# Layer-norm application moved from VectorE and GpSimd to ScalarE, with earlier token scatter and earlier slot-row prefetch

A Trainium2 kernel in raw Bass, reviewed for correctness before it was run.

## The reference

~~~python
import numpy as np
import jax
import jax.numpy as jnp
def _softmax(x, axis=-1):
    return jax.nn.softmax(x, axis=axis)
def _gelu(x):
    return jax.nn.gelu(x, approximate=True)
def _silu(x):
    return jax.nn.silu(x)
def _sigmoid(x):
    return jax.nn.sigmoid(x)
def _layernorm(x, axis=-1, eps=1e-05):
    m = jnp.mean(x, axis=axis, keepdims=True)
    v = jnp.var(x, axis=axis, keepdims=True)
    return (x - m) / jnp.sqrt(v + eps)
def _scatter_add(tgt, idx, src, axis=0):
    return tgt.at[idx].add(src)
def _segment_sum(src, seg, n):
    return jax.ops.segment_sum(src, seg, n)
kernel_name = 'mk_prb_d1_jaxref_r8_b80a78'
def setup_inputs(seed: int=0):
    np.random.seed(seed)
    _w = jnp.asarray
    def _L0_attn_setup():
        import jax, jax.numpy as jnp
        import numpy as np
        B, N, D_IN, D_OUT = (4, 256, 128, 128)
        key = jax.random.key(seed)
        k = jax.random.split(key, 6)
        x = jax.random.normal(k[0], (B, N, D_IN), dtype=jnp.float32)
        sc_in = 1.0 / np.sqrt(D_IN)
        sc_out = 1.0 / np.sqrt(D_OUT)
        W_spin = jax.random.uniform(k[1], (D_OUT, D_IN), jnp.float32, -sc_in, sc_in)
        b_spin = jax.random.uniform(k[2], (D_OUT,), jnp.float32, -sc_in, sc_in)
        W_global = jax.random.uniform(k[3], (D_OUT, D_OUT), jnp.float32, -sc_out, sc_out)
        W_J = jax.random.uniform(k[4], (D_OUT, D_OUT), jnp.float32, -sc_out, sc_out)
        beta = jnp.ones((1,), dtype=jnp.float32)
        return {'x': x, 'W_spin': W_spin, 'b_spin': b_spin, 'W_global': W_global, 'W_J': W_J, 'beta': beta}
    _L0_attn_in = _L0_attn_setup()
    def _L0_ffn_setup():
        import jax, jax.numpy as jnp
        import numpy as np
        B, S, H = (1, 128, 128)
        E = 128
        NEXP = 16
        TOPK = 2
        ALPHA = 1.702
        LIMIT = 7.0
        def _moe_forward(x, Wg, bg, Wgu, bgu, Wd, bd):
            b, s, h = x.shape
            xt = x.reshape(-1, h)
            logits = xt @ Wg.T + bg
            top_vals, top_idx = jax.lax.top_k(logits, TOPK)
            rw = jax.nn.softmax(top_vals.astype(jnp.float32), axis=-1).astype(xt.dtype)
            onehot = jax.nn.one_hot(top_idx, NEXP, dtype=xt.dtype)
            cw = jnp.einsum('tk,tke->te', rw, onehot)
            gu = jnp.einsum('th,ehf->tef', xt, Wgu) + bgu[None]
            gate = gu[..., ::2]
            up = gu[..., 1::2]
            gate = jnp.minimum(gate, LIMIT)
            up = jnp.clip(up, -LIMIT, LIMIT)
            glu = gate * jax.nn.sigmoid(gate * ALPHA)
            gated = (up + 1.0) * glu
            out_e = jnp.einsum('tef,efh->teh', gated, Wd) + bd[None]
            out = jnp.einsum('teh,te->th', out_e, cw)
            return out.reshape(b, s, h)
        key = jax.random.key(seed)
        ks = jax.random.split(key, 8)
        hidden_states = jax.random.normal(ks[0], (B, S, H), dtype=jnp.float32)
        Wg = jax.random.normal(ks[1], (NEXP, H), dtype=jnp.float32) / np.sqrt(H)
        bg = jax.random.normal(ks[2], (NEXP,), dtype=jnp.float32) * 0.01
        Wgu = jax.random.normal(ks[3], (NEXP, H, 2 * E), dtype=jnp.float32) / np.sqrt(H)
        bgu = jax.random.normal(ks[4], (NEXP, 2 * E), dtype=jnp.float32) * 0.01
        Wd = jax.random.normal(ks[5], (NEXP, E, H), dtype=jnp.float32) / np.sqrt(E)
        bd = jax.random.normal(ks[6], (NEXP, H), dtype=jnp.float32) * 0.01
        return {'hidden_states': hidden_states, 'Wg': Wg, 'bg': bg, 'Wgu': Wgu, 'bgu': bgu, 'Wd': Wd, 'bd': bd}
    _L0_ffn_in = _L0_ffn_setup()
    _d = {'L0_attn_x': _L0_attn_in['x'], 'L0_attn_W_spin': _L0_attn_in['W_spin'], 'L0_attn_b_spin': _L0_attn_in['b_spin'], 'L0_attn_W_global': _L0_attn_in['W_global'], 'L0_attn_W_J': _L0_attn_in['W_J'], 'L0_attn_beta': _L0_attn_in['beta'], 'L0_ffn_Wg': _L0_ffn_in['Wg'], 'L0_ffn_bg': _L0_ffn_in['bg'], 'L0_ffn_Wgu': _L0_ffn_in['Wgu'], 'L0_ffn_bgu': _L0_ffn_in['bgu'], 'L0_ffn_Wd': _L0_ffn_in['Wd'], 'L0_ffn_bd': _L0_ffn_in['bd']}
    _x0 = _d['L0_attn_x']
    _d['L0_attn_x'] = jax.random.normal(jax.random.fold_in(jax.random.key(seed), 1), (2, 2048, 128), dtype=_x0.dtype)
    del _x0
    return _d
def reference(L0_attn_x, L0_attn_W_spin, L0_attn_b_spin, L0_attn_W_global, L0_attn_W_J, L0_attn_beta, L0_ffn_Wg, L0_ffn_bg, L0_ffn_Wgu, L0_ffn_bgu, L0_ffn_Wd, L0_ffn_bd):
    def _L0_attn_ref(x, W_spin, b_spin, W_global, W_J, beta):
        import jax, jax.numpy as jnp
        import numpy as np
        B, N, D_IN, D_OUT = (4, 256, 128, 128)
        s = jnp.einsum('bni,oi->bno', x, W_spin) + b_spin
        mean_field = jnp.mean(s, axis=1, keepdims=True)
        global_influence = jnp.einsum('bmd,od->bmo', mean_field, W_global)
        energy_fields = jnp.einsum('bnd,od->bno', s, W_J)
        scale = 1.0 / jnp.sqrt(jnp.float32(s.shape[2]))
        scores = jnp.einsum('bnd,bmd->bnm', energy_fields, s) * scale
        affinities = jax.nn.softmax(scores, axis=-1)
        local_field = jnp.einsum('bnm,bmd->bnd', affinities, s)
        return jnp.tanh(beta * (s + global_influence + local_field))
    def _L0_ffn_ref(hidden_states, Wg, bg, Wgu, bgu, Wd, bd):
        import jax, jax.numpy as jnp
        import numpy as np
        B, S, H = (1, 128, 128)
        E = 128
        NEXP = 16
        TOPK = 2
        ALPHA = 1.702
        LIMIT = 7.0
        def _moe_forward(x, Wg, bg, Wgu, bgu, Wd, bd):
            b, s, h = x.shape
            xt = x.reshape(-1, h)
            logits = xt @ Wg.T + bg
            top_vals, top_idx = jax.lax.top_k(logits, TOPK)
            rw = jax.nn.softmax(top_vals.astype(jnp.float32), axis=-1).astype(xt.dtype)
            onehot = jax.nn.one_hot(top_idx, NEXP, dtype=xt.dtype)
            cw = jnp.einsum('tk,tke->te', rw, onehot)
            gu = jnp.einsum('th,ehf->tef', xt, Wgu) + bgu[None]
            gate = gu[..., ::2]
            up = gu[..., 1::2]
            gate = jnp.minimum(gate, LIMIT)
            up = jnp.clip(up, -LIMIT, LIMIT)
            glu = gate * jax.nn.sigmoid(gate * ALPHA)
            gated = (up + 1.0) * glu
            out_e = jnp.einsum('tef,efh->teh', gated, Wd) + bd[None]
            out = jnp.einsum('teh,te->th', out_e, cw)
            return out.reshape(b, s, h)
        return _moe_forward(hidden_states, Wg, bg, Wgu, bgu, Wd, bd)
    x = L0_attn_x
    xn = _layernorm(x, axis=-1)
    x = x + _L0_attn_ref(xn, L0_attn_W_spin, L0_attn_b_spin, L0_attn_W_global, L0_attn_W_J, L0_attn_beta) + _L0_ffn_ref(xn, L0_ffn_Wg, L0_ffn_bg, L0_ffn_Wgu, L0_ffn_bgu, L0_ffn_Wd, L0_ffn_bd)
    return x
_drawn_inputs = setup_inputs
def setup_inputs(seed=0):
    import zlib
    import numpy as np
    out = dict(_drawn_inputs(seed))
    spreads = {}
    factors = {'L0_attn_W_global': 2.949, 'L0_attn_W_J': 5.979, 'L0_ffn_bgu': 8.0, 'L0_ffn_bd': 8.0}
    for name, (base, spread) in spreads.items():
        noise = np.random.default_rng([zlib.crc32(name.encode()), seed]).standard_normal(out[name].shape)
        drawn = base * np.exp(spread * noise) if base else spread * noise
        out[name] = jnp.asarray(drawn.astype(out[name].dtype))
    for name, factor in factors.items():
        out[name] = (out[name] * factor).astype(out[name].dtype)
    return out
~~~

## The kernel before

This version passed the check below.

Parts that the change does not touch are left out, as marked.

~~~python
from contextlib import ExitStack
import concourse.bass as bass
from concourse import mybir
F32 = mybir.dt.float32
F32R = mybir.dt.float32r
BF16 = mybir.dt.bfloat16
U32 = mybir.dt.uint32
I32 = mybir.dt.int32
ALU = mybir.AluOpType
ACT = mybir.ActivationFunctionType
AX = mybir.AxisListType
P = 128
EPS = 1e-5
LIMIT = 7.0
ALPHA = 1.702
def build(nc, x, W_spin, b_spin, W_global, W_J, beta, Wg, bg, Wgu, bgu, Wd, bd, out):
    NB, N, D = x.shape
    NE, _, F2 = Wgu.shape
    F = F2 // 2
    assert D == P and F == P and N % 512 == 0
    TB = N // P
    NT = NB * TB
    CB = TB // 4
    NCH = NT // 4
    NP = TB // 2
    NSLOT_TILES = 2 * NT + NE
    NG = NSLOT_TILES // 4
    WC = F2 + D
    SCALE = 1.0 / float(D) ** 0.5
    BIG = 3.0e38
    ROUTED_BY = 5
    SCATTER_STEP = 6
    assert NSLOT_TILES % 8 == 0 and NB == 2 and NE * NT == 512
    x_v = x.rearrange("b (p t) d -> b p t d", p=P)
    out_v = out.rearrange("b (p t) d -> b p t d", p=P)
    slots_x = nc.dram_tensor("slots_x", [NSLOT_TILES * P, D], F32, kind="Internal").ap()
    slots_y = nc.dram_tensor("slots_y", [NSLOT_TILES * P, D], F32, kind="Internal").ap()
    part = nc.dram_tensor("part", [P, TB, D], F32, kind="Internal").ap()
    bias_parts = nc.dram_tensor("bias_parts", [2, NE, WC], F32, kind="Internal").ap()
    slots_x_v = slots_x.rearrange("(s p) d -> p s d", p=P)
    slots_y_v = slots_y.rearrange("(s p) d -> p s d", p=P)
    with ExitStack() as ctx:
        def sb(name, shape, dt=F32):
            return ctx.enter_context(nc.sbuf_tensor(name, shape, dt))
        def ps(name, shape):
            return ctx.enter_context(nc.psum_tensor(name, shape, F32))
        def sem(name):
            return ctx.enter_context(nc.semaphore(name))
# ... lines 49 to 68 left out
        wspTh, wspTl = sb("wspTh", [P, P], F32R), sb("wspTl", [P, P], F32R)
        wjTh, wjTl = sb("wjTh", [P, P], F32R), sb("wjTl", [P, P], F32R)
        wglT = sb("wglT", [P, P])
        wgT2 = sb("wgT2", [P, 2 * NE], F32R)
        wgTh, wgTl = wgT2[:, 0:NE], wgT2[:, NE:2 * NE]
        gb = sb("gb", [P, D])
        bspin = sb("bspin", [P, 1])
        betac = sb("betac", [P, 1])
        bgr = sb("bgr", [P, NE])
        stats = sb("stats", [P, NT, 6])
        mv = sb("mv", [P, NT, 2])
        rstd = sb("rstd", [P, NT])
        epsc = sb("epsc", [P, 1])
        msum = sb("msum", [P, CB + 1])
        mx4 = sb("mx4", [P, 2, 4])
        nmax = sb("nmax", [P, 2])
        dn = sb("dn", [P, NT, 4])
        den = sb("den", [P, 2])
        rden = sb("rden", [P, 2])
        iot = sb("iot", [P, NSLOT_TILES], I32)
        w12 = sb("w12", [P, 2, NT])
        posu = sb("posu", [P, 2, NT], U32)
        lst = sb("lst", [1, 3, NSLOT_TILES])
        eidf, etmp, iotf = (lst[:, k] for k in range(3))
        ends = sb("ends", [P, NE])
# ... lines 94 to 104 left out
        MASK = bufs[6].rearrange("p (e t) -> p e t", e=NE)
# ... lines 106 to 110 left out
        S = ps("S", [P, 4, 512])
        T = ps("T", [P, 2, 512])
        O = ps("O", [P, 512])
        M = ps("M", [P, 512])
        ld_x = [sem(f"ld_x{c}") for c in range(NCH)]
        ld_w, ld_b = sem("ld_w"), sem("ld_b")
        ld_gu, ld_d = sem("ld_gu"), sem("ld_d")
        consts = sem("consts")
        route_consts = sem("route_consts")
        zeroed = sem("zeroed")
        dchain = sem("dchain")
        rstd_in, rstd_mid = sem("rstd_in"), sem("rstd_mid")
        rstd_ready = sem("rstd_ready")
        xn_ready = [sem("xn_ready0"), sem("xn_ready1")]
        wt_turned, wt_hi, wt_done = sem("wt_turned"), sem("wt_hi"), sem("wt_done")
        t_fill, t_hi, t_lo = sem("t_fill"), sem("t_hi"), sem("t_lo")
        m_fill, m_hi, m_lo = sem("m_fill"), sem("m_hi"), sem("m_lo")
        xT_used = sem("xT_used")
        log_done = sem("log_done")
        mean_ready, g_done, g_ready = sem("mean_ready"), sem("g_done"), sem("g_ready")
        dlt, exp_dlt = sem("dlt"), sem("exp_dlt")
        echain, eid_ready = sem("echain"), sem("eid_ready")
        log_out = sem("log_out")
        oh_ready, rank_fill, rank_out, routed = sem("oh_ready"), sem("rank_fill"), sem("rank_out"), sem("routed")
        w_hi, w_lo = sem("w_hi"), sem("w_lo")
        b_adj, b_hi, b_lo = sem("b_adj"), sem("b_hi"), sem("b_lo")
# ... lines 137 to 152 left out
        gu_done, gate_ready, up_ready, au_ready = sem("gu_done"), sem("gate_ready"), sem("up_ready"), sem("au_ready")
        th_ready, ga_ready, y_done, y_ready = sem("th_ready"), sem("ga_ready"), sem("y_done"), sem("y_ready")
        T_PRO = [0, 0]
        n = NCH + CB
        T_ATT = [n, 0]
        n += 4 * TB
        T_PRO[1] = n
        n += 2 * CB
        T_MOE = n
        n += 2 * NG
        T_ATT[1] = n
        M_PRO = [0, CB]
        def tiles_T(n):
            return T[:, n % 2].rearrange("p (a b) -> p a b", a=4)
        def bc(ap, shape, at):
            return ap.unsqueeze(at).broadcast_to(shape)
        block = ctx.enter_context(nc.Block())
        @block.sync
        def _(sp):
            with nc.allow_non_contiguous_dma(reason="small vectors"):
                def load_x(c):
                    b, t = c // CB, 4 * (c % CB)
                    sp.dma_start(xn[:, 4 * c:4 * c + 4], x_v[b][:, t:t + 4]).then_inc(ld_x[c], 16)
                load_x(0)
                load_x(1)
                sp.dma_start(w4_st[:, 0], W_spin).then_inc(ld_w, 16)
# ... lines 179 to 202 left out
                sp.dma_start(wb[0:2].bitcast(F32), bias_parts).then_inc(b_in, 16)
                sp.wait_ge(zeroed, 16)
                for k in range(NP):
                    if k:
                        sp.wait_ge(xb_out, k * 16)
                    sp.dma_start(xb[:], x_v[0][:, 2 * k:2 * k + 2]).then_inc(xb_in, 16)
                    sp.wait_ge(fin_ready, k + 1)
                    sp.dma_start(part[:, 2 * k:2 * k + 2], xb[:]).then_inc(xb_out, 16)
                sp.wait_ge(scat, 16 * 2 * NT)
                for u in range(2):
                    sp.dma_start(xy[:, u], slots_x_v[:, 4 * u:4 * u + 4]).then_inc(xg_in[u], 16)
                for g in range(NG + 2):
                    if 2 <= g + 2 < NG:
                        sp.wait_ge(gu_done, g + 1)
                        sp.dma_start(xy[:, g % 2], slots_x_v[:, 4 * g + 8:4 * g + 12]).then_inc(xg_in[g % 2], 16)
                    if g >= 2:
                        sp.wait_ge(y_ready, g - 1)
                        sp.dma_start(slots_y_v[:, 4 * g - 8:4 * g - 4], xy[:, 2 + g % 2]).then_inc(y_out[g % 2], 16)
                for k in range(NP):
                    sp.wait_ge(xb_out, k * 16 + NP * 16)
                    sp.dma_start(xb[:], x_v[1][:, 2 * k:2 * k + 2]).then_inc(xb_in, 16)
                    if k:
                        sp.wait_ge(rb_out, k * 16)
                    sp.dma_start(rb[:], part[:, 2 * k:2 * k + 2]).then_inc(rb_in, 16)
                    sp.wait_ge(rb_ready, k + 1)
                    sp.dma_start(out_v[0][:, 2 * k:2 * k + 2], rb[:]).then_inc(rb_out, 16)
# ... lines 229 to 233 left out
        def _(pool):
            nc.gpsimd.memset(xb[:], 0.0).then_inc(consts, 1)
            nc.gpsimd.memset(ident[:], 0.0).then_inc(consts, 1)
            nc.gpsimd.memset(tri[:], 1.0).then_inc(consts, 1)
            nc.gpsimd.memset(onesb[:], 1.0).then_inc(consts, 1)
            nc.gpsimd.iota(iot[:], [[1, NSLOT_TILES]], base=0, channel_multiplier=0).then_inc(consts, 1)
            nc.gpsimd.memset(epsc[:], EPS).then_inc(consts, 1)
            nc.gpsimd.memset(onesr[:].bitcast(F32), 1.0).then_inc(consts, 1)
            pool.wait_ge(consts, 7)
            nc.gpsimd.affine_select(out=ident[:], in_=ident[:], compare_op=ALU.not_equal, fill=1.0, base=0,
                                    pattern=[[-1, P]], channel_multiplier=1).then_inc(consts, 1)
            nc.gpsimd.affine_select(out=tri[:], in_=tri[:], compare_op=ALU.is_gt, fill=0.0, base=0,
                                    pattern=[[1, P]], channel_multiplier=-1).then_inc(consts, 1)
            nc.gpsimd.memset(MASK, 1.0).then_inc(route_consts, 1)
            nc.gpsimd.tensor_scalar(rev, iot[:, 0:NE], -1.0, float(NE), ALU.mult, ALU.add).then_inc(route_consts, 1)
            nc.gpsimd.tensor_scalar(j128, iot[:, 0:NT], float(P), None, ALU.mult).then_inc(route_consts, 1)
            pool.wait_ge(route_consts, 1)
            nc.gpsimd.memset(MASK[:, :, 0:1], 0.0).then_inc(route_consts, 1)
            for c in range(CB):
                pool.wait_ge(rstd_ready, c + 1)
                for t in range(TB + 4 * c, TB + 4 * c + 4):
                    ins = nc.gpsimd.tensor_scalar(xn[:, t], xn[:, t], mv[:, t, 0:1], rstd[:, t:t + 1],
                                                  ALU.subtract, ALU.mult)
                ins.then_inc(xn_ready[1], 1)
            nc.gpsimd.memset(wb[:].bitcast(F32), 0.0).then_inc(wb_clear, 1)
            pool.wait_ge(ld_d, 16)
            pool.wait_ge(ld_gu, 16)
            def cut_weights(k):
                part = slice(k * NE // 4, (k + 1) * NE // 4)
                nc.gpsimd.tensor_copy(wh[:, part], wl[:, part].bitcast(F32)).then_inc(w_hi, 1)
                pool.wait_ge(w_hi, k + 1)
                nc.gpsimd.tensor_tensor(wl[:, part], wl[:, part].bitcast(F32), wh[:, part].bitcast(F32),
                                        ALU.subtract).then_inc(w_lo, 1)
            def fin(g):
                pool.wait_ge(tanh_ready, g + 1)
                if g < NP:
                    pool.wait_ge(xb_in, 16 * (g + 1))
                else:
                    pool.wait_ge(base_ready, g + 1 - NP)
                nc.gpsimd.tensor_tensor(xb[:], xb[:], sg[:], ALU.add).then_inc(fin_ready, 1)
            def sg_step(g):
                k = g % NP
                if g:
                    pool.wait_ge(fin_ready, g)
                if k == 0:
                    pool.wait_ge(t_lo, T_PRO[g // NP] + (NCH + CB if g == 0 else 2 * CB))
                    pool.wait_ge(g_ready, g // NP + 1)
                nc.gpsimd.tensor_tensor(sg[:], sh[:, 2 * k:2 * k + 2].bitcast(F32), sl[:, 2 * k:2 * k + 2].bitcast(F32),
                                        ALU.add).then_inc(sg_half, 1)
                pool.wait_ge(sg_half, g + 1)
                nc.gpsimd.tensor_tensor(sg[:], sg[:], bc(gb[:], [P, 2, D], 1), ALU.add).then_inc(sg_ready, 1)
            def scatter(first, last):
                for t in range(first, last):
                    for c in range(2):
                        pool.indirect_dma_start(slots_x, bass.IndirectOffsetOnAxis(ap=posu[:, c, t:t + 1], axis=0),
                                                xn[:, t], None).then_inc(scat, 16)
            for k in range(NP):
                if k:
# ... lines 292 to 295 left out
                if k == ROUTED_BY:
                    pool.wait_ge(zeroed, 16)
                    pool.wait_ge(routed, 1)
                if k >= ROUTED_BY:
                    scatter(SCATTER_STEP * (k - ROUTED_BY), SCATTER_STEP * (k - ROUTED_BY + 1))
            fin(NP - 1)
            scatter(SCATTER_STEP * (NP - ROUTED_BY), NT)
            nc.gpsimd.tensor_copy(iotf, iot[0:1, :]).then_inc(echain, 1)
            for e in range(NE - 1):
                pool.wait_ge(echain, max(1, 2 * e))
                nc.gpsimd.tensor_scalar(etmp if e else eidf, iotf, ends[0:1, e:e + 1], None, ALU.is_ge).then_inc(echain, 1)
                if e:
                    pool.wait_ge(echain, 2 * e + 1)
                    nc.gpsimd.tensor_tensor(eidf, eidf, etmp, ALU.add).then_inc(echain, 1)
            four = eidf.rearrange("o (g a) -> o g a", a=4)
            packed = iotf[:, 0:NG]
            n_e = 2 * NE - 2
            pool.wait_ge(echain, n_e)
            nc.gpsimd.tensor_copy(packed, four[:, :, 3]).then_inc(echain, 1)
            for a in (2, 1, 0):
                pool.wait_ge(echain, n_e + 1)
                nc.gpsimd.tensor_scalar(packed, packed, float(NE), None, ALU.mult).then_inc(echain, 1)
                pool.wait_ge(echain, n_e + 2)
                nc.gpsimd.tensor_tensor(packed, packed, four[:, :, a], ALU.add).then_inc(echain, 1)
                n_e += 2
            pool.wait_ge(echain, n_e + 1)
            nc.gpsimd.tensor_copy(eid[:], packed).then_inc(eid_ready, 1)
            with pool.Fori(0, NG // 2) as j:
                for u in range(2):
                    pool.wait_ge(up_ready, 2 * j + u + 1)
                    pool.wait_ge(gate_ready, 2 * j + u + 1)
                    nc.gpsimd.tensor_tensor(gu_sb[:, u, 1], gu_sb[:, u, 1], gu_sb[:, u, 0], ALU.mult).then_inc(au_ready, 1)
            pool.wait_ge(y_out[0], 16 * (NG // 2))
            pool.wait_ge(y_out[1], 16 * (NG // 2))
            for k in range(NP):
                if k:
                    fin(NP + k - 1)
                sg_step(NP + k)
                for side, (g_sem, t0) in enumerate(((gat_a, 2 * k), (gat_b, TB + 2 * k))):
                    if k:
                        pool.wait_ge(rb_ready if side == 0 else base_ready, k)
                    for t in range(2):
                        for c in range(2):
# ... lines 339 to 343 left out
        def _(pe):
# ... lines 345 to 351 left out
            def turn(n, tile, parity, ready=None):
                t_free(n)
                for a in range(4):
                    m = nc.tensor.transpose(T[:, parity, a * P:(a + 1) * P], tile(a), ident[:])
                m.then_inc(t_fill, 1)
            pe.wait_ge(consts, 9)
            pe.wait_ge(ld_w, 112)
            for a in range(3):
                nc.tensor.transpose(S[:, 0, a * P:(a + 1) * P], w4_st[:, a], ident[:])
            nc.tensor.transpose(S[:, 0, 3 * P:3 * P + NE], w4_st[0:NE, 3], ident[0:NE, 0:NE]).then_inc(wt_turned, 1)
            def spin(c, m):
                xh, xl = xT[c % 4]
                if m:
                    pe.wait_ge(m_lo, m)
                three(M[:], wspTh[:], wspTl[:], flat(xh), flat(xl)).then_inc(m_fill, 1)
            def flat(ap):
                return ap.rearrange("p a b -> p (a b)")
            def turn_tokens(b, c, n):
                pe.wait_ge(xn_ready[b], c + 1)
                turn(n, lambda a: xn[:, b * TB + 4 * c + a], n % 2)
            turn_tokens(0, 0, 0)
            turn_tokens(0, 1, 1)
            pe.wait_ge(wt_done, 1)
            for c in range(NCH):
                pe.wait_ge(t_lo, c + 1)
                if c < CB:
                    spin(c, c)
                if c + 2 < NCH:
                    turn_tokens((c + 2) // CB, (c + 2) % CB, c + 2)
                xh, xl = xT[c % 4]
                for a in range(4):
# ... lines 383 to 386 left out
            def s_rows(b, n0):
                for c in range(CB):
# ... lines 389 to 391 left out
                    for a in range(4):
                        o = T[:, n % 2, a * P:(a + 1) * P]
                        nc.tensor.matmul(o, sTh[:, (4 * c + a) * P:(4 * c + a + 1) * P], identr[:], start=True, stop=False)
                        m = nc.tensor.matmul(o, sTl[:, (4 * c + a) * P:(4 * c + a + 1) * P], identr[:], start=False, stop=True)
                    m.then_inc(t_fill, 1)
            def global_row(b):
                pe.wait_ge(mean_ready, b + 1)
# ... lines 399 to 414 left out
            def turn_prob(q, half, n, j):
                t_free(n + j)
                pe.wait_ge(exp_done, 4 * q + j + 1)
                for a in range(4):
                    m = nc.tensor.transpose(T[:, j % 2, a * P:(a + 1) * P],
                                            prob[:, half, (4 * j + a) * P:(4 * j + a + 1) * P], ident[:])
                m.then_inc(t_fill, 1)
            def stage(q, half, n):
                for j in range(4):
# ... lines 424 to 436 left out
            def attention(b):
# ... lines 438 to 440 left out
                else:
                    pe.wait_ge(up_ready, NG)
                pe.wait_ge(e_lo, g0 + 1)
                for j in range(4):
# ... lines 445 to 481 left out
            turn_tokens(1, 0, T_PRO[1])
            turn_tokens(1, 1, T_PRO[1] + 1)
            for c in range(CB):
                pe.wait_ge(t_lo, T_PRO[1] + c + 1)
                spin(c, M_PRO[1] + c)
                if c + 2 < CB:
                    turn_tokens(1, c + 2, T_PRO[1] + c + 2)
            s_rows(1, T_PRO[1] + CB)
            global_row(1)
            def turn_slots(n, u, bank, count):
                pe.wait_ge(xg_in[u], count)
                turn(n, lambda a: xy[:, u, a], bank)
            def rows_fill(g):
                return T_MOE + (g if isinstance(g, int) and g < 2 else 2 * g - 2)
            def gated_fill(g):
                return T_MOE + 2 * g + (2 if isinstance(g, int) and g >= NG - 2 else 3) - (1 if isinstance(g, int) and g == NG - 1 else 0)
            def experts_of(g):
                four = nc.values_load(eid[0:1, bass.ds(g, 1)], engines=(mybir.EngineType.PE,), min_val=0,
                                      max_val=NE ** 4 - 1,
                                      skip_runtime_bounds_check_because="four experts of the chip's own list")
                return [((four >> (4 * a)) & (NE - 1)) * WC for a in range(4)]
            def gate_up(g, u, n):
                experts = experts_of(g)
                pe.wait_ge(t_lo, n + 1)
                if not (isinstance(g, int) and g < 2):
                    pe.wait_ge(up_ready, g - 1)
                xh, xl = xT[u]
                for a, e in enumerate(experts):
# ... lines 510 to 512 left out
                    m = three(o, xh[:, a], xl[:, a], wh2[:, cols], wl2[:, cols], start=False)
                m.then_inc(gu_done, 1)
            def turn_gated(g, u, n, bank):
                pe.wait_ge(ga_ready, g + 1)
# ... lines 517 to 554 left out
            down(NG - 1, 1, gated_fill(NG - 1))
            pe.wait_ge(y_ready, NG)
            energy(0)
            attention(1)
        @block.scalar
        def _(act):
            def hi(n, parity, dst, src=None):
                act.wait_ge(t_fill, n + 1)
                nc.scalar.activation(dst, T[:, parity].rearrange("p (a b) -> p a b", a=4), ACT.Copy).then_inc(t_hi, 1)
            act.wait_ge(consts, 9)
            nc.scalar.activation(identr[:], ident[:], ACT.Copy).then_inc(wt_hi, 1)
            def deviation(c):
                act.wait_ge(rstd_in, c + 1)
                nc.scalar.activation(rstd[:, 4 * c:4 * c + 4], mv[:, 4 * c:4 * c + 4, 1], ACT.Sqrt,
                                     bias=epsc[:]).then_inc(rstd_mid, 1)
            for c in range(CB):
                deviation(c)
            act.wait_ge(wt_turned, 1)
            nc.scalar.activation(wspTh[:], S[:, 0, 0:P], ACT.Copy).then_inc(wt_hi, 1)
            nc.scalar.activation(wjTh[:], S[:, 0, P:2 * P], ACT.Copy).then_inc(wt_hi, 1)
            nc.scalar.activation(wglT[:], S[:, 0, 2 * P:3 * P], ACT.Copy).then_inc(wt_hi, 1)
            nc.scalar.activation(wgTh, S[:, 0, 3 * P:3 * P + NE], ACT.Copy).then_inc(wt_hi, 1)
            def spin_hi(b, c):
                act.wait_ge(m_fill, M_PRO[b] + c + 1)
                nc.scalar.activation(sTh[:, 512 * c:512 * c + 512], M[:], ACT.Identity, bias=bspin[:],
                                     accum_out=msum[:, c:c + 1]).then_inc(m_hi, 1)
            def tokens_hi(c, n):
                if 4 <= n < NCH:
                    act.wait_ge(log_done, n - 3)
                hi(n, n % 2, xT[c % 4][0])
            def rows_of_s(b, n0):
                for c in range(CB):
                    hi(n0 + c, c % 2, sh[:, 4 * c:4 * c + 4])
            tokens_hi(0, 0)
            tokens_hi(1, 1)
            for c in range(NCH):
                if c < CB:
                    spin_hi(0, c)
                if c + 2 < NCH:
                    tokens_hi(c + 2, c + 2)
                if c < CB:
                    deviation(CB + c)
                if c == 1:
                    act.wait_ge(b_adj, 1)
                    nc.scalar.activation(b_hl[0], b_ad, ACT.Copy).then_inc(b_hi, 1)
            def energy_hi(g):
                act.wait_ge(e_fill, g + 1)
                nc.scalar.activation(eTh[:], M[:, 0:2 * P], ACT.Copy, scale=SCALE).then_inc(e_hi, 1)
            def expo(q, half, j):
                nc.scalar.activation(prob[:, half, 512 * j:512 * j + 512], S[:, j], ACT.Exp, bias=nmax[:, half:half + 1],
                                     accum_out=dn2[:, bass.ds(4 * q + j, 1)]).then_inc(exp_done, 1)
            def prob_hi(n, half, j):
                hi(n + j, j % 2, pTh[:, 4 * j:4 * j + 4, half * P:(half + 1) * P])
            def stage(q, half, n):
# ... lines 609 to 613 left out
            def out_T(g):
                act.wait_ge(pv_done, g + 1)
                nc.scalar.activation(oT[:], O[:, 0:2 * P], ACT.Copy).then_inc(oT_ready, 1)
            def tanh_step(g):
                act.wait_ge(pre_ready, g + 1)
                nc.scalar.activation(sg[:], sg[:], ACT.Tanh, scale=betac[:]).then_inc(tanh_ready, 1)
            def attention(b):
                q0, g0, n0 = b * TB, b * NP, T_ATT[b]
                if b == 0:
                    act.wait_ge(log_done, NCH)
                    act.wait_ge(b_out, 32)
                if b == 0:
                    global_copy(0)
                act.wait_ge(max_ready, q0 + 1)
                expo(q0, 0, 0)
                stage(q0, 0, n0)
                energy_hi(g0 + 1)
                act.wait_ge(max_ready, q0 + 2)
                expo(q0 + 1, 1, 0)
                def pair(i, first=False, last=False):
                    stage(q0 + 2 * i + 1, 1, n0 + 8 * i + 4)
                    if not first:
                        tanh_step(g0 + i - 1)
                    act.wait_ge(max_ready, q0 + 2 * i + 3)
                    for j in range(4):
                        expo(q0 + 2 * i + 2, 0, j)
                    if b == 0 and isinstance(i, int) and i == 2:
                        act.wait_ge(dlt, 1)
                        nc.scalar.activation(mk[:, 5], mk[:, 4], ACT.Exp).then_inc(exp_dlt, 1)
                    for j in range(3):
                        prob_hi(n0 + 8 * i + 8, 0, j)
                    act.wait_ge(max_ready, q0 + 2 * i + 4)
                    expo(q0 + 2 * i + 3, 1, 0)
                    out_T(g0 + i)
# ... lines 648 to 661 left out
            def global_copy(b):
                act.wait_ge(g_done, b + 1)
                nc.scalar.activation(gb[:], O[:, 0:D], ACT.Copy).then_inc(g_ready, 1)
            energy_hi(0)
# ... lines 666 to 669 left out
            for c in range(CB):
                spin_hi(1, c)
                if c + 2 < CB:
                    tokens_hi(c + 2, T_PRO[1] + c + 2)
            act.wait_ge(sg_ready, NP)
            rows_of_s(1, T_PRO[1] + CB)
            global_copy(1)
            def rows_hi(n, bank, g, u):
                if not (isinstance(g, int) and g < 2):
                    act.wait_ge(gu_done, g - 1)
                hi(n, bank, xT[u][0])
            def gated_hi(n, bank, g, u):
                if not (isinstance(g, int) and g < 2):
                    act.wait_ge(y_done, g - 1)
                hi(n, bank, gT[u][0])
            def sigmoid_half(g, u):
                act.wait_ge(gate_ready, g + 1)
                if not (isinstance(g, int) and g == 0):
                    act.wait_ge(ga_ready, g)
                nc.scalar.activation(th[:], gu_sb[:, u, 0], ACT.Tanh, scale=ALPHA).then_inc(th_ready, 1)
            def y_copy(g, u, stored):
                act.wait_ge(y_done, g + 1)
                if not (isinstance(stored, int) and stored == 0):
                    act.wait_ge(y_out[u], stored)
                nc.scalar.activation(xy[:, 2 + u], (O, M)[u][:].rearrange("p (a d) -> p a d", a=4),
                                     ACT.Copy).then_inc(y_ready, 1)
# ... lines 696 to 719 left out
        def _(dve):
            v = nc.vector
            count = [0]
            def link(ins):
                count[0] += 1
                ins.then_inc(dchain, 1)
                dve.wait_ge(dchain, count[0])
            def lo(n, parity, dst, high):
                dve.wait_ge(t_hi, n + 1)
                v.tensor_tensor(dst, T[:, parity].rearrange("p (a b) -> p a b", a=4), high.bitcast(F32),
                                ALU.subtract).then_inc(t_lo, 1)
            def spin_lo(b, c):
                dve.wait_ge(m_hi, M_PRO[b] + c + 1)
                v.scalar_tensor_tensor(out=sTl[:, 512 * c:512 * c + 512], in0=M[:], scalar=bspin[:],
                                       in1=sTh[:, 512 * c:512 * c + 512].bitcast(F32), op0=ALU.add,
                                       op1=ALU.subtract).then_inc(m_lo, 1)
            def mean_step(b):
                dve.wait_ge(m_hi, M_PRO[b] + CB)
                link(v.tensor_reduce(msum[:, CB:CB + 1], msum[:, 0:CB], AX.X, ALU.add))
                link(v.tensor_scalar(msum[:, CB:CB + 1], msum[:, CB:CB + 1], 1.0 / N, None, ALU.mult))
                v.tensor_scalar(oT[:, 0:P], ident[:], 0.0, msum[:, CB:CB + 1], ALU.mult, ALU.add).then_inc(mean_ready, 1)
            def moments(c):
                dve.wait_ge(ld_x[c], 16)
                for t in range(4 * c, 4 * c + 4):
                    ins = v.bn_stats(stats[:, t], xn[:, t])
                link(ins)
                for t in range(4 * c, 4 * c + 4):
                    ins = v.bn_aggr(mv[:, t], stats[:, t])
                ins.then_inc(rstd_in, 1)
            def normalise(c):
                dve.wait_ge(rstd_mid, c + 1)
                r = rstd[:, 4 * c:4 * c + 4]
                if c >= CB:
                    v.reciprocal(r, r).then_inc(rstd_ready, 1)
                    return
                link(v.reciprocal(r, r))
                for t in range(4 * c, 4 * c + 4):
                    ins = v.tensor_scalar(xn[:, t], xn[:, t], mv[:, t, 0:1], rstd[:, t:t + 1],
                                          ALU.subtract, ALU.mult)
                ins.then_inc(xn_ready[0], 1)
            moments(0)
            moments(1)
            normalise(0)
            moments(2)
            normalise(1)
            moments(3)
            normalise(2)
            dve.wait_ge(wt_hi, 5)
            v.tensor_tensor(wspTl[:], S[:, 0, 0:P], wspTh[:].bitcast(F32), ALU.subtract)
            v.tensor_tensor(wjTl[:], S[:, 0, P:2 * P], wjTh[:].bitcast(F32), ALU.subtract)
            v.tensor_tensor(wgTl, S[:, 0, 3 * P:3 * P + NE], wgTh.bitcast(F32), ALU.subtract).then_inc(wt_done, 1)
            def tokens_lo(c, n):
                lo(n, n % 2, xT[c % 4][1], xT[c % 4][0])
            def rows_of_s(b, n0):
                for c in range(CB):
                    lo(n0 + c, c % 2, sl[:, 4 * c:4 * c + 4], sh[:, 4 * c:4 * c + 4])
            tokens_lo(0, 0)
            normalise(3)
            tokens_lo(1, 1)
            for c in range(NCH):
                if c < CB:
                    spin_lo(0, c)
                if c + 2 < NCH:
                    tokens_lo(c + 2, c + 2)
                if c < CB:
                    moments(CB + c)
                if 1 <= c <= CB:
                    normalise(CB + c - 1)
                if c == 0:
                    dve.wait_ge(ld_b, 32)
                    pairs = "p (f s) -> p f s"
                    v.tensor_copy(b_ad[:, F2:WC], b_st[:, F2:WC])
                    v.tensor_copy(b_ad[:, 0:F2].rearrange(pairs, s=2)[:, :, 0], b_st[:, 0:F2].rearrange(pairs, s=2)[:, :, 0])
                    v.tensor_scalar(b_ad[:, 0:F2].rearrange(pairs, s=2)[:, :, 1], b_st[:, 0:F2].rearrange(pairs, s=2)[:, :, 1],
                                    1.0, None, ALU.add).then_inc(b_adj, 1)
                if c == 2:
                    dve.wait_ge(b_hi, 1)
                    v.tensor_tensor(b_hl[1], b_ad, b_hl[0].bitcast(F32), ALU.subtract).then_inc(b_lo, 1)
            sh3 = [P, NT, NE]
            def copy_logits():
# ... lines 800 to 817 left out
            def choices():
                v.tensor_tensor(mk[:, 4], mk[:, 2], mk[:, 0], ALU.subtract).then_inc(dlt, 1)
                link(v.tensor_tensor(OH2, KEY, bc(mk[:, 3], sh3, 2), ALU.is_equal))
                v.tensor_tensor(th[:].bitcast(BF16)[:, 0:NT * NE].rearrange("p (t e) -> p t e", t=NT), OH1, OH2,
                                ALU.add).then_inc(oh_ready, 1)
                dve.wait_ge(rank_fill, 1)
                v.tensor_copy(TOT_E, M[:].rearrange("p (t e) -> p e t", t=NT)).then_inc(rank_out, 1)
            flat = [P, NE, NT]
            by_expert = "p (e t) -> p e t"
            TOT_F, INC_F = bufs[4], bufs[5]
            TOT_E, INC_E, KEY_E = (w.rearrange(by_expert, e=NE) for w in (bufs[4], bufs[5], bufs[1]))
            def expert_starts():
# ... lines 830 to 838 left out
                dve.wait_ge(rank_fill, 2)
                v.tensor_copy(LOGIT, M[:].rearrange("p (t e) -> p t e", t=NT)).then_inc(rank_out, 1)
            def slots():
                dve.wait_ge(rank_out, 2)
# ... lines 843 to 856 left out
            def energy_lo(g):
                dve.wait_ge(e_hi, g + 1)
                v.scalar_tensor_tensor(out=eTl[:], in0=M[:, 0:2 * P], scalar=SCALE, in1=eTh[:].bitcast(F32),
                                       op0=ALU.mult, op1=ALU.subtract).then_inc(e_lo, 1)
            def bank_max(q, half, j):
                dve.wait_ge(score_done, 4 * q + j + 1)
# ... lines 863 to 876 left out
            def combine(g, q):
                dve.wait_ge(exp_done, 4 * q + 8)
                v.tensor_reduce(den[:], dn[:, bass.ds(q, 2)], AX.X, ALU.add).then_inc(den_ready, 1)
                dve.wait_ge(den_ready, 2 * g + 1)
                v.reciprocal(rden[:], den[:]).then_inc(den_ready, 1)
                dve.wait_ge(den_ready, 2 * g + 2)
                dve.wait_ge(back_done, g + 1)
                dve.wait_ge(sg_ready, g + 1)
                for a in range(2):
                    ins = v.scalar_tensor_tensor(out=sg[:, a], in0=O[:, (2 + a) * P:(3 + a) * P], scalar=rden[:, a:a + 1],
                                                 in1=sg[:, a], op0=ALU.mult, op1=ALU.add)
                ins.then_inc(pre_ready, 1)
            def add_experts(dst, side, t, k, half_base, done):
                for c in range(2):
# ... lines 891 to 894 left out
                    if c == 0:
                        ins.then_inc(ffn_half, 1)
                        dve.wait_ge(ffn_half, 2 * k + half_base + 1)
                ins.then_inc(done, 1)
            def base(b, i):
                if b == 0:
# ... lines 901 to 907 left out
            def attention(b):
                q0, g0, n0 = b * TB, b * NP, T_ATT[b]
                for j in range(4):
                    ins = bank_max(q0, 0, j)
                ins.then_inc(max4, 1)
                tile_max(q0, 0)
                stage(q0, 0, n0)
# ... lines 915 to 952 left out
            def gate_up(g, u):
                dve.wait_ge(gu_done, g + 1)
                t3 = S[:, 2 * u:2 * u + 2].rearrange("p b (a f s) -> p (b a) f s", a=2, s=2)
                gate, up = (gu_sb[:, u, s].rearrange("p (a f) -> p a f", a=4) for s in range(2))
# ... lines 957 to 986 left out
_INS = ["L0_attn_x", "L0_attn_W_spin", "L0_attn_b_spin", "L0_attn_W_global", "L0_attn_W_J", "L0_attn_beta",
        "L0_ffn_Wg", "L0_ffn_bg", "L0_ffn_Wgu", "L0_ffn_bgu", "L0_ffn_Wd", "L0_ffn_bd"]
def kernel(**inputs):
# ... lines 990 to 995 left out
    for name in _INS:
        a = _np.ascontiguousarray(inputs[name])
        arrays[f"in_{name}"] = a
        args.append(nc.dram_tensor(f"in_{name}", a.shape, _mybir.dt.from_np(a.dtype), kind="ExternalInput").ap())
    shape = inputs["L0_attn_x"].shape
    args.append(nc.dram_tensor("out_y", shape, _mybir.dt.float32, kind="ExternalOutput").ap())
# ... lines 1002 to 1005 left out
~~~

## The change

The change applies the layer norm on ScalarE as one `Identity` activation per tile, with `rstd` as scale and a new `shift` = -mean·rstd as bias. VectorE then computes only the moments, the reciprocal and the shift, and GpSimd drops its share of the normalisation. One `xn_ready` semaphore replaces two. The routed-token scatter starts one pair earlier through `ROUTED_BY = 4`, and the slot-row loads are released once PE has transposed the previous rows rather than once the gate/up matmuls are done.

~~~diff
--- before.py
+++ after.py
@@ -27,9 +27,9 @@
     NG = NSLOT_TILES // 4
     WC = F2 + D
     SCALE = 1.0 / float(D) ** 0.5
     BIG = 3.0e38
-    ROUTED_BY = 5
+    ROUTED_BY = 4
     SCATTER_STEP = 6
     assert NSLOT_TILES % 8 == 0 and NB == 2 and NE * NT == 512
     x_v = x.rearrange("b (p t) d -> b p t d", p=P)
     out_v = out.rearrange("b (p t) d -> b p t d", p=P)
@@ -77,8 +77,9 @@
         bgr = sb("bgr", [P, NE])
         stats = sb("stats", [P, NT, 6])
         mv = sb("mv", [P, NT, 2])
         rstd = sb("rstd", [P, NT])
+        shift = sb("shift", [P, NT])
         epsc = sb("epsc", [P, 1])
         msum = sb("msum", [P, CB + 1])
         mx4 = sb("mx4", [P, 2, 4])
         nmax = sb("nmax", [P, 2])
@@ -120,9 +121,9 @@
         zeroed = sem("zeroed")
         dchain = sem("dchain")
         rstd_in, rstd_mid = sem("rstd_in"), sem("rstd_mid")
         rstd_ready = sem("rstd_ready")
-        xn_ready = [sem("xn_ready0"), sem("xn_ready1")]
+        xn_ready = sem("xn_ready")
         wt_turned, wt_hi, wt_done = sem("wt_turned"), sem("wt_hi"), sem("wt_done")
         t_fill, t_hi, t_lo = sem("t_fill"), sem("t_hi"), sem("t_lo")
         m_fill, m_hi, m_lo = sem("m_fill"), sem("m_hi"), sem("m_lo")
         xT_used = sem("xT_used")
@@ -161,10 +162,14 @@
         T_MOE = n
         n += 2 * NG
         T_ATT[1] = n
         M_PRO = [0, CB]
-        def tiles_T(n):
-            return T[:, n % 2].rearrange("p (a b) -> p a b", a=4)
+        def rows_fill(g):
+            return T_MOE + (g if isinstance(g, int) and g < 2 else 2 * g - 2)
+        def gated_fill(g):
+            if isinstance(g, int) and g >= NG - 2:
+                return T_MOE + g + NG
+            return T_MOE + 2 * g + 3
         def bc(ap, shape, at):
             return ap.unsqueeze(at).broadcast_to(shape)
         block = ctx.enter_context(nc.Block())
         @block.sync
@@ -211,10 +216,10 @@
                 sp.wait_ge(scat, 16 * 2 * NT)
                 for u in range(2):
                     sp.dma_start(xy[:, u], slots_x_v[:, 4 * u:4 * u + 4]).then_inc(xg_in[u], 16)
                 for g in range(NG + 2):
-                    if 2 <= g + 2 < NG:
-                        sp.wait_ge(gu_done, g + 1)
+                    if g + 2 < NG:
+                        sp.wait_ge(t_fill, rows_fill(g) + 1)
                         sp.dma_start(xy[:, g % 2], slots_x_v[:, 4 * g + 8:4 * g + 12]).then_inc(xg_in[g % 2], 16)
                     if g >= 2:
                         sp.wait_ge(y_ready, g - 1)
                         sp.dma_start(slots_y_v[:, 4 * g - 8:4 * g - 4], xy[:, 2 + g % 2]).then_inc(y_out[g % 2], 16)
@@ -248,14 +253,8 @@
             nc.gpsimd.tensor_scalar(rev, iot[:, 0:NE], -1.0, float(NE), ALU.mult, ALU.add).then_inc(route_consts, 1)
             nc.gpsimd.tensor_scalar(j128, iot[:, 0:NT], float(P), None, ALU.mult).then_inc(route_consts, 1)
             pool.wait_ge(route_consts, 1)
             nc.gpsimd.memset(MASK[:, :, 0:1], 0.0).then_inc(route_consts, 1)
-            for c in range(CB):
-                pool.wait_ge(rstd_ready, c + 1)
-                for t in range(TB + 4 * c, TB + 4 * c + 4):
-                    ins = nc.gpsimd.tensor_scalar(xn[:, t], xn[:, t], mv[:, t, 0:1], rstd[:, t:t + 1],
-                                                  ALU.subtract, ALU.mult)
-                ins.then_inc(xn_ready[1], 1)
             nc.gpsimd.memset(wb[:].bitcast(F32), 0.0).then_inc(wb_clear, 1)
             pool.wait_ge(ld_d, 16)
             pool.wait_ge(ld_gu, 16)
             def cut_weights(k):
@@ -366,9 +365,9 @@
                 three(M[:], wspTh[:], wspTl[:], flat(xh), flat(xl)).then_inc(m_fill, 1)
             def flat(ap):
                 return ap.rearrange("p a b -> p (a b)")
             def turn_tokens(b, c, n):
-                pe.wait_ge(xn_ready[b], c + 1)
+                pe.wait_ge(xn_ready, b * CB + c + 1)
                 turn(n, lambda a: xn[:, b * TB + 4 * c + a], n % 2)
             turn_tokens(0, 0, 0)
             turn_tokens(0, 1, 1)
             pe.wait_ge(wt_done, 1)
@@ -490,12 +489,8 @@
             global_row(1)
             def turn_slots(n, u, bank, count):
                 pe.wait_ge(xg_in[u], count)
                 turn(n, lambda a: xy[:, u, a], bank)
-            def rows_fill(g):
-                return T_MOE + (g if isinstance(g, int) and g < 2 else 2 * g - 2)
-            def gated_fill(g):
-                return T_MOE + 2 * g + (2 if isinstance(g, int) and g >= NG - 2 else 3) - (1 if isinstance(g, int) and g == NG - 1 else 0)
             def experts_of(g):
                 four = nc.values_load(eid[0:1, bass.ds(g, 1)], engines=(mybir.EngineType.PE,), min_val=0,
                                       max_val=NE ** 4 - 1,
                                       skip_runtime_bounds_check_because="four experts of the chip's own list")
@@ -566,10 +561,19 @@
             def deviation(c):
                 act.wait_ge(rstd_in, c + 1)
                 nc.scalar.activation(rstd[:, 4 * c:4 * c + 4], mv[:, 4 * c:4 * c + 4, 1], ACT.Sqrt,
                                      bias=epsc[:]).then_inc(rstd_mid, 1)
-            for c in range(CB):
-                deviation(c)
+            def normalise(c):
+                act.wait_ge(rstd_ready, c + 1)
+                for t in range(4 * c, 4 * c + 4):
+                    ins = nc.scalar.activation(xn[:, t], xn[:, t], ACT.Identity, bias=shift[:, t:t + 1],
+                                               scale=rstd[:, t:t + 1])
+                ins.then_inc(xn_ready, 1)
+            deviation(0)
+            deviation(1)
+            normalise(0)
+            deviation(2)
+            normalise(1)
             act.wait_ge(wt_turned, 1)
             nc.scalar.activation(wspTh[:], S[:, 0, 0:P], ACT.Copy).then_inc(wt_hi, 1)
             nc.scalar.activation(wjTh[:], S[:, 0, P:2 * P], ACT.Copy).then_inc(wt_hi, 1)
             nc.scalar.activation(wglT[:], S[:, 0, 2 * P:3 * P], ACT.Copy).then_inc(wt_hi, 1)
@@ -585,16 +589,20 @@
             def rows_of_s(b, n0):
                 for c in range(CB):
                     hi(n0 + c, c % 2, sh[:, 4 * c:4 * c + 4])
             tokens_hi(0, 0)
+            deviation(3)
+            normalise(2)
             tokens_hi(1, 1)
+            normalise(3)
             for c in range(NCH):
                 if c < CB:
                     spin_hi(0, c)
+                    deviation(CB + c)
                 if c + 2 < NCH:
                     tokens_hi(c + 2, c + 2)
-                if c < CB:
-                    deviation(CB + c)
+                if 1 <= c <= CB:
+                    normalise(CB + c - 1)
                 if c == 1:
                     act.wait_ge(b_adj, 1)
                     nc.scalar.activation(b_hl[0], b_ad, ACT.Copy).then_inc(b_hi, 1)
             def energy_hi(g):
@@ -745,26 +753,21 @@
                 link(ins)
                 for t in range(4 * c, 4 * c + 4):
                     ins = v.bn_aggr(mv[:, t], stats[:, t])
                 ins.then_inc(rstd_in, 1)
-            def normalise(c):
+            def inverse(c):
                 dve.wait_ge(rstd_mid, c + 1)
                 r = rstd[:, 4 * c:4 * c + 4]
-                if c >= CB:
-                    v.reciprocal(r, r).then_inc(rstd_ready, 1)
-                    return
                 link(v.reciprocal(r, r))
-                for t in range(4 * c, 4 * c + 4):
-                    ins = v.tensor_scalar(xn[:, t], xn[:, t], mv[:, t, 0:1], rstd[:, t:t + 1],
-                                          ALU.subtract, ALU.mult)
-                ins.then_inc(xn_ready[0], 1)
+                v.scalar_tensor_tensor(out=shift[:, 4 * c:4 * c + 4], in0=mv[:, 4 * c:4 * c + 4, 0], scalar=-1.0, in1=r,
+                                       op0=ALU.mult, op1=ALU.mult).then_inc(rstd_ready, 1)
             moments(0)
             moments(1)
-            normalise(0)
+            inverse(0)
             moments(2)
-            normalise(1)
+            inverse(1)
             moments(3)
-            normalise(2)
+            inverse(2)
             dve.wait_ge(wt_hi, 5)
             v.tensor_tensor(wspTl[:], S[:, 0, 0:P], wspTh[:].bitcast(F32), ALU.subtract)
             v.tensor_tensor(wjTl[:], S[:, 0, P:2 * P], wjTh[:].bitcast(F32), ALU.subtract)
             v.tensor_tensor(wgTl, S[:, 0, 3 * P:3 * P + NE], wgTh.bitcast(F32), ALU.subtract).then_inc(wt_done, 1)
@@ -773,9 +776,9 @@
             def rows_of_s(b, n0):
                 for c in range(CB):
                     lo(n0 + c, c % 2, sl[:, 4 * c:4 * c + 4], sh[:, 4 * c:4 * c + 4])
             tokens_lo(0, 0)
-            normalise(3)
+            inverse(3)
             tokens_lo(1, 1)
             for c in range(NCH):
                 if c < CB:
                     spin_lo(0, c)
@@ -783,9 +786,9 @@
                     tokens_lo(c + 2, c + 2)
                 if c < CB:
                     moments(CB + c)
                 if 1 <= c <= CB:
-                    normalise(CB + c - 1)
+                    inverse(CB + c - 1)
                 if c == 0:
                     dve.wait_ge(ld_b, 32)
                     pairs = "p (f s) -> p f s"
                     v.tensor_copy(b_ad[:, F2:WC], b_st[:, F2:WC])
~~~

## The check

The check is the build for the chip, then a run in the instruction-level simulator with its race detector on. The run must end, and the outputs must be finite and agree with the reference within bounds. The ways it can end:

A. it passes
B. a data race: two accesses to the same memory (SBUF, PSUM or DRAM) that nothing orders, a PSUM bank conflict among them
C. a semaphore race: a wait that different increments can meet, or an increment or clear that is not ordered with a wait and can change what the wait sees
D. deadlock or hang: instructions wait on each other for ever, whether the build finds the cycle, the simulator stops, or the run times out
E. NaN or inf turns up in an output or on the way
F. wrong values: finite, but they differ from the reference by more than the check allows
G. a read of memory that was never written or still holds another tile's data, or an access out of bounds
H. the build refuses the kernel: no space, an operand or instruction that the hardware rules do not allow, or a check of the builder such as low-precision accumulation
I. the chip stops the program with an error

## The review, before the run

**Normalise numerics and operands.** `shift` is mean·(-1)·rstd, and ScalarE computes x·rstd + shift. This equals (x - mean)·rstd up to fp32 rounding. `scale=` with a [P,1] operand is already used by `tanh_step`, and `bias=` by `spin_hi`. The rounding change of about 1e-7 should not move a top-2 choice.

**rstd, mv and shift.** The chain is bn_aggr → `rstd_in` → Sqrt → `rstd_mid` → `link(v.reciprocal(r, r))` → shift → `rstd_ready` → ScalarE. Every producer and consumer is ordered, and each chunk has its own columns.

**xn in place.** bn_stats precedes `rstd_ready` on VectorE, so ScalarE overwrites only after the moments were read. PE waits `xn_ready, b * CB + c + 1`. A single engine increments it in the order 0..7, so there is no semaphore ambiguity. The scatter reads xn only after `routed`, which descends from the logits and so from all eight `xn_ready` increments.

**Slot prefetch.** With NG = 20, `rows_fill` is +0, +1, +2, +4, … and `gated_fill` is +3, +5, …, +37, +38, +39. These are the same values as the old formulas. `t_fill` at `rows_fill(g) + 1` means PE has finished reading `xy[:, g % 2]`, so the reload is safe.

**ROUTED_BY = 4.** The scatters cover 0–6, 6–12, 12–18, 18–24 and then 24–32, which still gives 64 increments of 16. GpSimd now blocks on `routed` one pair earlier. This is safe if VectorE finishes `slots()` before it needs the sixth `sg_ready`. The lines that place `slots()` are not shown, so some doubt remains.

**Engine order in the prologue.** VectorE and ScalarE now exchange more handshakes, so both programs were followed in order.
- ScalarE runs deviation 0, 1, normalise 0, deviation 2, normalise 1, the weight copies, `tokens_hi(0,0)`, deviation 3, normalise 2, `tokens_hi(1,1)`, normalise 3.
- VectorE runs moments 0, 1, inverse 0, moments 2, inverse 1, moments 3, inverse 2, the weight lows, `tokens_lo(0,0)`, inverse 3, `tokens_lo(1,1)`.
- Each wait there is met. For example, deviation 3 needs `rstd_in` 4, which moments 3 gave earlier. At the end `rstd_in` = 4, `t_hi` = 2 and `xn_ready` = 4.

**First trip of the chunk loop, c = 0.** This place deserves the least trust. ScalarE now runs `spin_hi(0, c)`, then `deviation(CB + c)`, and only then `tokens_hi(c + 2, c + 2)`.
- `deviation(4)` executes `act.wait_ge(rstd_in, c + 1)` with value 5. The fifth increment comes only from `moments(4)`.
- VectorE's loop order is unchanged: `spin_lo(0, c)`, `tokens_lo(c + 2, c + 2)`, `moments(CB + c)`.
- `tokens_lo(2, 2)` executes `dve.wait_ge(t_hi, n + 1)` with value 3. The third `t_hi` increment comes only from ScalarE's `tokens_hi(2, 2)`, which stands behind `deviation(4)`.

ScalarE therefore waits for `rstd_in` 5 behind VectorE's `tokens_lo(2,2)`. VectorE waits for `t_hi` 3 behind ScalarE's `deviation(4)`. No other instruction increments either semaphore: `rstd_in` is raised only in `moments`, and `t_hi` only in `hi`.

The old ScalarE loop put `tokens_hi` before `deviation`, which matched VectorE's order. PE does not break the cycle. It fills T for chunk 2 and later stops at `t_lo` 3.

**Other risks.** `shift` adds 128 bytes per partition. The `wb` clear now runs earlier on GpSimd, and nothing shown aliases `wb`. The removed `tiles_T` has no use in the visible code. No unordered access was found before the stall.

Chances: A 2%, B 1%, C 1%, D 93%, E 0.5%, F 0.5%, G 0.5%, H 1%, I 0.5%.
Forecast: D

## The result

The version deadlocked.

~~~text
DeadlockException: Deadlock detected!
simulate(): machine quiescent with 29 timeline(s) still parked — deadlock:
  core 0 I-279: parked on SemWait { wait: SyncWait { sync_type: semaphore, id: 125, ant_name: Some("t_lo"), wait_mode: sem_ge_imm, wait_value: Some(12), wait_reg: None }, receive_overhead_ns: 8 }
  core 0 I-4205: parked on SemWait { wait: SyncWait { sync_type: semaphore, id: 116, ant_name: Some("rstd_in"), wait_mode: sem_ge_imm, wait_value: Some(5), wait_reg: None }, receive_overhead_ns: 8 }
  core 0 I-4207: parked on DeviceAcquire { device: Engine { engine: Activation, component: WAIT_STAGE }, role: OTHER, parts: DeviceParts { mask: 65535, mode: 0 } }
  core 0 I-4209: parked on DeviceAcquire { device: Engine { engine: Activation, component: WAIT_STAGE }, role: OTHER, parts: DeviceParts { mask: 65535, mode: 0 } }
  core 0 I-4211: parked on DeviceAcquire { device: Engine { engine: Activation, component: WAIT_STAGE }, role: OTHER, parts: DeviceParts { mask: 65535, mode: 0 } }
  core 0 I-4213: parked on DeviceAcquire { device: Engine { engine: Activation, component: WAIT_STAGE }, role: OTHER, parts: DeviceParts { mask: 65535, mode: 0 } }
  core 0 I-4215: parked on DeviceAcquire { device: Engine { engine: Activation, component: WAIT_STAGE }, role: OTHER, parts: DeviceParts { mask: 65535, mode: 0 } }
  core 0 I-4216: parked on DeviceAcquire { device: Engine { engine: Activation, component: WAIT_STAGE }, role: OTHER, parts: DeviceParts { mask: 65535, mode: 0 } }
  core 0 I-4217: parked on DeviceAcquire { device: Engine { engine: Activation, component: WAIT_STAGE }, role: OTHER, parts: DeviceParts { mask: 65535, mode: 0 } }
  core 0 I-4218: parked on DeviceAcquire { device: Engine { engine: Activation, component: WAIT_STAGE }, role: OTHER, parts: DeviceParts { mask: 65535, mode: 0 } }
  core 0 I-4222: parked on DeviceAcquire { device: Engine { engine: Activation, component: ISSUE_QUEUE }, role: OTHER, parts: DeviceParts { mask: 65535, mode: 0 } }
  core 0 I-4988: parked on SemWait { wait: SyncWait { sync_type: semaphore, id: 124, ant_name: Some("t_hi"), wait_mode: sem_ge_imm, wait_value: Some(3), wait_reg: None }, receive_overhead_ns: 7 }
  core 0 I-4990: parked on DeviceAcquire { device: Engine { engine: DVE, component: WAIT_STAGE }, role: OTHER, parts: DeviceParts { mask: 65535, mode: 0 } }
  core 0 I-4991: parked on DeviceAcquire { device: Engine { engine: DVE, component: WAIT_STAGE }, role: OTHER, parts: DeviceParts { mask: 65535, mode: 0 } }
[cut]
~~~

## The repair

A later version passed the same check. Against the failing version:

~~~diff
--- before.py
+++ after.py
@@ -591,21 +591,22 @@
                     hi(n0 + c, c % 2, sh[:, 4 * c:4 * c + 4])
             tokens_hi(0, 0)
             deviation(3)
             normalise(2)
             tokens_hi(1, 1)
             normalise(3)
             for c in range(NCH):
                 if c < CB:
                     spin_hi(0, c)
-                    deviation(CB + c)
                 if c + 2 < NCH:
                     tokens_hi(c + 2, c + 2)
+                if c < CB:
+                    deviation(CB + c)
                 if 1 <= c <= CB:
                     normalise(CB + c - 1)
                 if c == 1:
                     act.wait_ge(b_adj, 1)
                     nc.scalar.activation(b_hl[0], b_ad, ACT.Copy).then_inc(b_hi, 1)
             def energy_hi(g):
                 act.wait_ge(e_fill, g + 1)
                 nc.scalar.activation(eTh[:], M[:, 0:2 * P], ACT.Copy, scale=SCALE).then_inc(e_hi, 1)
             def expo(q, half, j):
~~~

## Why

**The fault.** The change moved one call in ScalarE's chunk loop. The body now begins with `spin_hi(0, c)`, `deviation(CB + c)`, `tokens_hi(c + 2, c + 2)`. VectorE's loop kept its order: `spin_lo(0, c)`, `tokens_lo(c + 2, c + 2)`, `moments(CB + c)`. The two engines now take the same two exchanges in opposite orders.

**Counts on entering the loop.** Here N = 2048, so TB = 16, NT = 32, CB = 4 and NCH = 8.
- VectorE has run `moments(0)` to `moments(3)`, each ending in `ins.then_inc(rstd_in, 1)`, so `rstd_in` is 4.
- ScalarE has run `tokens_hi(0, 0)` and `tokens_hi(1, 1)`, each raising `t_hi` once, so `t_hi` is 2.

**Trip c = 0, in code order.**
- ScalarE runs `spin_hi(0, 0)`, then `deviation(4)`, whose `act.wait_ge(rstd_in, c + 1)` asks for 5. Behind it stands `tokens_hi(2, 2)`, which would raise `t_hi` to 3.
- VectorE runs `spin_lo(0, 0)`, then `tokens_lo(2, 2)`, whose `dve.wait_ge(t_hi, n + 1)` asks for 3. Behind it stands `moments(4)`, which would raise `rstd_in` to 5.

ScalarE waits for VectorE's `moments(4)`, and VectorE waits for ScalarE's `tokens_hi(2, 2)`. Each missing increment stands behind the other of the two waits, in its own engine's in-order stream.

**The message.** These two waits are in the report. I-4205 is parked on `rstd_in` with `wait_value: Some(5)`, and I-4988 on `t_hi` with `wait_value: Some(3)`. The entries parked on the Activation and DVE `WAIT_STAGE`, and the one on the Activation `ISSUE_QUEUE`, are instructions held up in those engines.

I-279 waits for `t_lo` 12. That equals GpSimd's wait in `sg_step(0)`, `T_PRO[0] + NCH + CB` = 0 + 8 + 4. It is a bystander, because `t_lo` cannot pass 2 while VectorE stands at `tokens_lo(2, 2)`. The entry does not print its engine, and lines are left out, so that match rests on the number alone.

**The repair.** It moves `deviation(CB + c)` back behind `tokens_hi(c + 2, c + 2)`, and changes nothing else. ScalarE then raises `t_hi` to 3 before it asks for `rstd_in` 5. VectorE passes `tokens_lo(2, 2)`, runs `moments(4)` and releases `deviation(4)`.

The next trip follows too. `normalise(4)` at c = 1 needs `rstd_ready` 5, from `inverse(4)`, which needs `rstd_mid` 5, already given by `deviation(4)` in trip 0. This removes the cycle itself, since no wait was weakened or dropped.

**What has nothing to do with it.** These parts remain in the version that passed:
- the move of the normalisation to ScalarE and the `shift` tile;
- the single `xn_ready` semaphore;
- `ROUTED_BY = 4`;
- the `rows_fill` prefetch wait.

**Not settled.** The tool output is cut, so where PE and the remaining parked timelines stood is not shown. No run shows which speed the order with `deviation` first was meant to gain, or whether reordering VectorE's loop to match would also have worked (not run).

## On a chip

The fault would hang a chip as well: each wait needs an increment queued behind the other engine's wait, and the Trainium skill's page "TensorE: Matmul & The Clock Gate" says that the ScalarE and VectorE queues are strict FIFO. The skill's page "Debugging Trainium Hangs" names an unsatisfiable set of semaphore waits as a cause of kernel hangs; no chip run is shown.

## The review in hindsight

The forecast of D was right, and the cycle it named is the one the tool printed, `rstd_in` 5 against `t_hi` 3. The step that decided it was writing both engines' loop bodies side by side for c = 0 and counting both semaphores on entry, after the straight-line prologue had been found sound.

Two statements went further than the printed code. "No other instruction increments either semaphore" covers lines that are left out, and the stated stop of PE at `t_lo` 3 also depends on `t_free`, which is not printed. Neither carries the argument: the two parked waits confirm the cycle, and PE plays no part in it.

The doubt about `ROUTED_BY = 4` was fairly left open, since the placement of `slots()` is not printed. The passing version keeps that value, which closes it for this check.

## What to carry to other kernels

When a call that waits is moved within one engine's loop, write down the loop bodies of every engine it exchanges semaphores with, and check that the paired waits and increments come in a compatible order. Count each semaphore on entry to the first trip; if the increment that one wait needs stands behind another engine's wait, and that wait needs an increment behind the first, the kernel stops there. A long deadlock report is read by finding the semaphore waits whose missing increments stand behind one another, and treating entries parked on an engine's wait stage or issue queue as the backlog.
